# A change to a kernel

A Trainium2 kernel in raw Bass. Each change is traced through the code before it is run; then its result is given, and at the end why.

## The inputs

From the reference program:

~~~python
kernel_name = 'mk_adaln_d1_jaxref_r8_479349'
_drawn_inputs = setup_inputs
def setup_inputs(seed: int=0):
    np.random.seed(seed)
    _w = jnp.asarray
    def _L0_attn_setup():
        import jax, jax.numpy as jnp
        import numpy as np
        B, S, H = (4, 256, 256)
        key = jax.random.key(seed)
        k1, k2, k3 = jax.random.split(key, 3)
        xav_qkv = float(np.sqrt(6.0 / (H + 3 * H)))
        xav_out = float(np.sqrt(6.0 / (H + H)))
        return {'hidden_states': jax.random.normal(k1, (B, S, H), dtype=jnp.float32), 'w_qkv': jax.random.uniform(k2, (3 * H, H), minval=-xav_qkv, maxval=xav_qkv, dtype=jnp.float32), 'b_qkv': jnp.zeros((3 * H,), dtype=jnp.float32), 'w_out': jax.random.uniform(k3, (H, H), minval=-xav_out, maxval=xav_out, dtype=jnp.float32), 'b_out': jnp.zeros((H,), dtype=jnp.float32)}
    _L0_attn_in = _L0_attn_setup()
    def _L0_ffn_setup():
        import jax, jax.numpy as jnp
        import numpy as np
        GROUP_SIZE = 64
        def ternary_quant(w_fp32, g=GROUP_SIZE):
            w = w_fp32.astype(jnp.bfloat16)
            w_g = w.reshape(-1, g)
            scale = jnp.clip(jnp.mean(jnp.abs(w_g), axis=-1, keepdims=True), 1e-08, None)
            q = jnp.clip(jnp.round(w_g / scale), -1, 1)
            w_hat = (q * scale).reshape(w.shape)
            return w + jax.lax.stop_gradient(w_hat - w)
        def rms_norm(x):
            eps = jnp.finfo(x.dtype).eps.astype(jnp.float32)
            xf = x.astype(jnp.float32)
            inv = jax.lax.rsqrt(jnp.mean(xf * xf, axis=-1, keepdims=True) + eps)
            return (xf * inv).astype(x.dtype)
        key = jax.random.key(seed)
        k1, k2, k3 = jax.random.split(key, 3)
        B, S, D = (2, 256, 256)
        H = 4 * D
        x = jax.random.normal(k1, (B, S, D), dtype=jnp.float32).astype(jnp.bfloat16)
        w_gate_up = jax.random.normal(k2, (2 * H, D), dtype=jnp.float32) * 0.02
        w_proj = jax.random.normal(k3, (D, H), dtype=jnp.float32) * 0.02
        return {'x': x, 'w_gate_up': w_gate_up, 'w_proj': w_proj}
    _L0_ffn_in = _L0_ffn_setup()
    _L0_c = _w((lambda *s: np.random.randn(*s).astype(np.float32) * 0.05)(2, 256))
    _L0_wmod = _w((lambda *s: np.random.randn(*s).astype(np.float32) * 0.05)(256, 6 * 256) * 256 ** (-0.5))
    _d = {'L0_attn_hidden_states': _L0_attn_in['hidden_states'], 'L0_attn_w_qkv': _L0_attn_in['w_qkv'], 'L0_attn_b_qkv': _L0_attn_in['b_qkv'], 'L0_attn_w_out': _L0_attn_in['w_out'], 'L0_attn_b_out': _L0_attn_in['b_out'], 'L0_ffn_w_gate_up': _L0_ffn_in['w_gate_up'], 'L0_ffn_w_proj': _L0_ffn_in['w_proj'], 'L0_c': _L0_c, 'L0_wmod': _L0_wmod}
    _x0 = _d['L0_attn_hidden_states']
    _d['L0_attn_hidden_states'] = jax.random.normal(jax.random.fold_in(jax.random.key(seed), 1), (2, 512, 256), dtype=_x0.dtype)
    del _x0
    return _d
def setup_inputs(seed=0):
    import zlib
    import numpy as np
    out = dict(_drawn_inputs(seed))
    spreads = {'L0_attn_b_qkv': (0.0, 0.333), 'L0_attn_b_out': (0.0, 0.338)}
    factors = {}
    for name, (base, spread) in spreads.items():
        noise = np.random.default_rng([zlib.crc32(name.encode()), seed]).standard_normal(out[name].shape)
        drawn = base * np.exp(spread * noise) if base else spread * noise
        out[name] = jnp.asarray(drawn.astype(out[name].dtype))
    for name, factor in factors.items():
        out[name] = (out[name] * factor).astype(out[name].dtype)
    return out
~~~

## The kernel

This version passes the check below. Parts that the changes do not touch are left out, as marked.

~~~python
import concourse.bass as bass
from concourse import mybir
from contextlib import ExitStack
F32 = mybir.dt.float32
F32R = mybir.dt.float32r
BF16 = mybir.dt.bfloat16
FP16 = mybir.dt.float16
ALU = mybir.AluOpType
ACT = mybir.ActivationFunctionType
AX = mybir.AxisListType
P = 128
B, S, D = 2, 512, 256
HID = 4 * D
TB = S // P
NT = B * TB
DC = D // P
HT = HID // P
GROUP = 64
CH = 1024
NG = CH // GROUP
GU_CHUNKS = 2 * HID * D // (P * CH)
PR_CHUNKS = D * HID // (P * CH)
NCH = GU_CHUNKS + PR_CHUNKS
CT = HT // PR_CHUNKS
STAGE = 4
WARM = [7, 3]
SCALE = 1.0 / 16.0
LN_EPS = 1e-5
RMS_EPS = 2.0 ** -23
MIN_SCALE = 1.0011717677116394e-08
MAGIC = 1.5 * 2.0 ** 23
SPLIT = 1.0 + 2.0 ** -9
SA, CA, GA, SB, CB, GB = range(6)
RATIO_STEPS = 5
QORDER = [0, 2, 1, 3, 4, 5]
BLOCKS = [(0, 0), (1, 0), (0, 1), (1, 1)]
HIDDEN = [(c, b, t) for c, b in BLOCKS for t in range(CT)]
W_T_AFTER = [2, 3, 5, 7]
MODB_AT = 1
GB_AT = 3
Z2T_AFTER = 6
QUANT_AT = [[(1, 5), (2, 0)], [(2, 1), (2, 2), (2, 3)], [(2, 4), (2, 5), (3, 0)], [(3, 1), (3, 2), (3, 3)],
            [(3, 4), (3, 5), (4, 0)], [(4, 1), (4, 2), (4, 3)], [(4, 4), (4, 5), (5, 0), (5, 1)],
            [(5, 2), (5, 3), (5, 4)], [(5, 5)]]
W_T_AFTER_HIDDEN = [4, 11]
MS0_AFTER = 13
_ORDER = [
    ("cols", 6), ("A", 0), ("vecs", 1), ("modA", 6), ("woT", 7), ("zT", 0, 0, 4), ("zT", 0, 1, 5),
    ("M", 0), ("modG", 6), ("T", 0, 0, 2), ("T", 0, 1, 3), ("cbo", 6), ("gaB", 4), ("V", 0, 6), ("V", 1, 7),
    ("zT", 1, 0, 4), ("zT", 1, 1, 5), ("S", 0, 0), ("S", 1, 1), ("V", 2, 6), ("V", 3, 7),
    ("T", 1, 0, 2), ("T", 1, 1, 3), ("gcbB", 4), ("V", 4, 6), ("V", 5, 7), ("V", 6, 6), ("V", 7, 7),
]
for _m in range(NT + 1):
    if _m < NT:
        _ORDER.append(("PT", _m, 2 + _m % 2))
    if _m + 2 < NT:
        _ORDER.append(("S", _m + 2, _m % 2))
    if _m >= 1:
        _ORDER.append(("PV", _m - 1, 7 - _m % 2))
    if _m == MODB_AT:
        _ORDER.append(("modB", 4))
    if _m == GB_AT:
        _ORDER.append(("gbB", 4))
    if _m in W_T_AFTER:
        _ORDER.append(("wT", QORDER[W_T_AFTER.index(_m)], 4 + _m % 2))
    if _m == Z2T_AFTER:
        _ORDER += [("z2T", 0, 0, 4), ("z2T", 0, 1, 5)]
for _u in range(len(HIDDEN)):
    _ORDER += [("gate", _u, _u % 2), ("up", _u, 2 + _u % 2)]
    if _u == 2:
        _ORDER += [("z2T", 1, 0, 4), ("z2T", 1, 1, 5)]
    if _u in W_T_AFTER_HIDDEN:
        _ORDER.append(("wT", QORDER[len(W_T_AFTER) + W_T_AFTER_HIDDEN.index(_u)], 4 + _u % 2))
    if _u == MS0_AFTER:
        _ORDER.append(("ms", 0, 4))
for _n in range(NT):
    _ORDER.append(("Y", _n, 6 + _n % 2))
    if _n == 1:
        _ORDER.append(("ms", 1, 5))
USES, BEFORE, _last = {}, {}, {}
for _u in _ORDER:
    _bank, _use = _u[-1], _u[:-1]
    USES[_use] = (_bank, sum(1 for _b, _ in USES.values() if _b == _bank))
    if _bank in _last:
        BEFORE[_use] = _last[_bank]
    _last[_bank] = _use
def build(nc, x_d, wqkv_d, bqkv_d, wout_d, bout_d, wgu_d, wpr_d, c_d, wmod_d, out_d):
    ctx = ExitStack()
    with ctx:
        attention = ExitStack()
        def sb(name, shape, dt=F32, scope=ctx):
            return scope.enter_context(nc.sbuf_tensor(name, shape, dt))
        def sem(name):
            return ctx.enter_context(nc.semaphore(name))
        x = sb("x", [P, NT, D])
        z = sb("z", [P, NT, D])
        ident = sb("ident", [P, P])
        identb = sb("identb", [P, P], BF16)
# ... lines 99 to 113 left out
        gcbB = sb("gcbB_sb", [P, B, D])
        gbB = sb("gbB_sb", [P, B, D])
        uk = sb("uk", [P, DC])
        bqr = sb("bqr", [P, 2, P])
# ... lines 118 to 139 left out
        wq = sb("wq", [P, NCH, CH], BF16)
        gsum = sb("gsum", [P, NCH, NG])
        gscale = sb("gscale", [P, NCH, NG], BF16)
        ginv = sb("ginv", [P, NCH, NG])
        quant = sb("quant", [P, 2, CH], FP16)
        absw = sb("absw", [P, CH], BF16)
# ... lines 146 to 172 left out
        bank = [ctx.enter_context(nc.psum_tensor(f"bank{k}", [P, 512], F32)) for k in range(8)]
# ... lines 174 to 194 left out
        s_modA = sem("s_modA")
        s_modB = sem("s_modB")
        s_Ahi = sem("s_Ahi")
        s_A = sem("s_A")
# ... lines 199 to 222 left out
        s_ratio = [sem(f"s_ratio{k}") for k in range(2)]
        s_gsum = sem("s_gsum")
        s_scaleB = sem("s_scaleB")
        s_what = sem("s_what")
# ... lines 227 to 237 left out
        def written(eng, *use):
            k, n = USES[use]
            eng.wait_ge(bank_written[k], n + 1)
            return bank[k]
        def reader_done(name, *at):
            if name in ("S", "PT", "PV", "V", "gate", "up", "Y", "ms"):
                return {"S": s_prob, "PT": s_probT, "PV": s_res, "V": s_V, "gate": s_sg, "up": s_g,
                        "Y": s_y, "ms": s_msq}[name], at[0] + 1
            if name in ("zT", "T", "z2T"):
                return s_T if name == "T" else s_h, DC * (at[0] + (B if name == "z2T" else 0)) + at[1] + 1
            if name == "wT":
                return s_wT, QORDER.index(at[0]) + 1
            return {"cols": (s_cols, 1), "modA": (s_mod, 1), "modG": (s_mod, 2), "modB": (s_mod, 3), "A": (s_A, 1),
                    "woT": (s_woT, 1), "vecs": (s_vecs, 1), "M": (s_M, 1), "cbo": (s_cbo, 1),
                    "gaB": (s_B, 1), "gcbB": (s_B, 2), "gbB": (s_B, 3)}[name]
        def added(u):
            return sum(1 for c, b, t in HIDDEN[:u + 1] if c * CT + t)
        block = ctx.enter_context(nc.Block())
        @block.sync
        def _(sp):
            x_v = x_d.rearrange("b (p i) d -> b p (i d)", p=P)
            wmod_v = wmod_d.rearrange("(p k) n -> p k n", p=P)
            wqkv_v = wqkv_d.rearrange("(m p j) d -> p m (j d)", m=3, p=P)
            wqkv_s = wqkv[:, :, :, :].rearrange("p m j d -> p m (j d)")
            def load_x(b):
                for half in range(2):
                    i = TB // 2 * half
                    sp.dma_start(x[:, b * TB + i:b * TB + i + 2, :].rearrange("p i d -> p (i d)"),
                                 x_v[b, :, i * D:(i + 2) * D]).then_inc(d_x[2 * b + half], 16)
            sp.dma_start(rows[0:2, :], c_d).then_inc(d_rows, 16)
            sp.dma_start(rows[2:5, :], bqkv_d.rearrange("(r d) -> r d", r=3)).then_inc(d_rows, 16)
            sp.dma_start(rows[5:6, :], bout_d.rearrange("(r d) -> r d", r=1)).then_inc(d_rows, 16)
            sp.dma_start(wqkv_s[:, 0:2, :], wqkv_v[:, 0:2, :]).then_inc(d_wqk, 16)
            load_x(0)
            sp.dma_start(wmod[:, :, 0:2 * D], wmod_v[:, :, 0:2 * D]).then_inc(d_modA, 16)
            sp.dma_start(wout[:, :, :], wout_d.rearrange("(o p) d -> p o d", p=P)).then_inc(d_wout, 16)
            sp.dma_start(wmod[:, :, 2 * D:3 * D], wmod_v[:, :, 2 * D:3 * D]).then_inc(d_modG, 16)
            sp.dma_start(wqkv_s[:, 2, :], wqkv_v[:, 2, :]).then_inc(d_wv, 16)
            load_x(1)
            gu_v = wgu_d.rearrange("(c p t) d -> c p (t d)", p=P, t=CT)
            pr_v = wpr_d.rearrange("(o p) h -> o p h", p=P)
            for k, c in enumerate(QORDER):
                if k == 2:
                    sp.dma_start(wmod[:, :, 3 * D:6 * D], wmod_v[:, :, 3 * D:6 * D]).then_inc(d_modB, 16)
                if k >= STAGE:
                    sp.wait_ge(s_cast, k - STAGE + 1)
                src = gu_v[c] if c < GU_CHUNKS else pr_v[c - GU_CHUNKS]
                sp.dma_start(raw[:, k % STAGE, :], src).then_inc(d_w[k], 16)
            out_v = out_d.rearrange("b (p i) d -> b p (i d)", p=P)
            for n in range(0, NT, 2):
                sp.wait_ge(s_out, n + 2)
                b, i = n // TB, n % TB
                sp.dma_start(out_v[b, :, i * D:(i + 2) * D],
                             x[:, n:n + 2, :].rearrange("p i d -> p (i d)")).then_inc(d_out, 16)
            sp.wait_ge(d_out, 16 * NT // 2)
        @block.gpsimd
        def _(pool):
# ... lines 295 to 303 left out
            def link(ins):
                chain[0] += 1
                ins.then_inc(s_pool, 1)
                pool.wait_ge(s_pool, chain[0])
            pool.wait_ge(s_const, 3)
            def rstd_of(b):
                t = slice(b * TB, b * TB + TB)
                pool.wait_ge(s_mv, b + 1)
                link(pool.tensor_scalar(ve[:, t], mv[:, t, 1], LN_EPS, None, ALU.add))
                pool.tensor_tensor(rstd[:, t], ve[:, t], nhalf[:, t], ALU.pow).then_inc(s_rstd, 1)
            def add_bias(n):
                pool.wait_ge(s_B, 2)
                pool.wait_ge(s_z, n + 1)
                pool.tensor_tensor(x[:, n, :], x[:, n, :], gcbB[:, n // TB, :], ALU.add).then_inc(s_xb, 1)
            def rstd2_of(n):
                pool.wait_ge(s_mv2, n + 1)
                link(pool.tensor_scalar(ve2[:, n:n + 1], mv2[:, n, 1:2], LN_EPS, None, ALU.add))
                pool.tensor_tensor(rstd2[:, n:n + 1], ve2[:, n:n + 1], nhalf[:, n:n + 1],
                                   ALU.pow).then_inc(s_rstd2, 1)
            def rms_of(b):
                t = slice(b * TB, b * TB + TB)
                pool.wait_ge(s_msq, b + 1)
                pool.tensor_tensor(rms[:, t], msq[:, t], nhalf[:, t], ALU.pow).then_inc(s_rms, 1)
            def straight_through(k, step):
                w, t = wq[:, QORDER[k], :], what[:, k % 2, :]
                if step == 0:
                    pool.wait_ge(s_what, k + 1)
                    pool.tensor_tensor(t, t, w, ALU.subtract).then_inc(s_tern, 1)
                else:
                    pool.wait_ge(s_tern, 2 * k + 1)
                    pool.tensor_tensor(w, w, t, ALU.add).then_inc(s_tern, 1)
            def values_lo(n):
                pool.wait_ge(s_V, n + 1)
                pool.wait_ge(s_Vhi, n + 1)
                pool.tensor_tensor(Vlo[:, n, :], z[:, n, :], Vhi[:, n, :].bitcast(F32),
                                   ALU.subtract).then_inc(s_Vlo, 1)
            def input_lo(use):
                for dc in range(DC):
                    pool.wait_ge(s_hi, DC * use + dc + 1)
                    pool.tensor_tensor(hlo[:, dc, use % B, :], h32[:, dc, :], hhi[:, dc, use % B, :].bitcast(F32),
                                       ALU.subtract).then_inc(s_lo, 1)
            rstd_of(0)
            input_lo(0)
            rstd_of(1)
            values_lo(0)
            values_lo(1)
            input_lo(1)
            values_lo(2)
            values_lo(3)
            straight_through(0, 0)
            straight_through(0, 1)
            add_bias(0)
            add_bias(1)
            for n in range(TB, NT):
                values_lo(n)
            straight_through(1, 0)
            straight_through(1, 1)
            for n in range(NT):
                if n + 2 < NT:
                    add_bias(n + 2)
                rstd2_of(n)
                if n == Z2T_AFTER - 1:
                    input_lo(B)
                if n in (2, 4, 6, 7):
                    k = {2: 2, 4: 3, 6: 4, 7: 5}[n]
                    straight_through(k, 0)
                    straight_through(k, 1)
            for u, (c, b, t) in enumerate(HIDDEN):
                if u == 4:
                    input_lo(B + 1)
                if c * CT + t == 0:
                    continue
                pool.wait_ge(s_sq, u + 1)
                ins = pool.tensor_tensor(acc[:, b, :], acc[:, b, :], sq[:, u % 2, :], ALU.add)
                ins.then_inc(s_acc, 1)
                pool.wait_ge(s_acc, added(u))
                if u == MS0_AFTER + 1:
                    rms_of(0)
            rms_of(1)
        @block.scalar
        def _(act):
            act.wait_ge(s_cols, 1)
            act.activation(ec[:, :, :], cols[:, 0, :, 0:2], ACT.Exp, scale=-1.0).then_inc(s_ec, 1)
            def input_chunk(name, b, dc, shift):
                use = DC * (b + (B if name == "z2T" else 0)) + dc
                ps = written(act, name, b, dc)
                if b == 0 and dc == 0:
                    act.wait_ge(s_modA if name == "zT" else s_modB, 1)
                if use >= DC:
                    act.wait_ge(s_lo, use - DC + 1)
                act.activation(h32[:, dc, :], ps[:, :], ACT.Identity, bias=modc[:, shift, dc, b:b + 1],
                               scale=modc[:, shift + 1, dc, b:b + 1]).then_inc(s_h, 1)
                act.wait_ge(s_h, use + 1)
                act.activation(hhi[:, dc, b, :], h32[:, dc, :], ACT.Copy).then_inc(s_hi, 1)
            def t_hi(b, dc):
                ps = written(act, "T", b, dc)
                if b == 0 and dc == 0:
                    act.wait_ge(s_vecs, 1)
                act.activation(Thi[:, dc, b, :], ps[:, :], ACT.Identity, bias=uk[:, dc:dc + 1]).then_inc(s_Thi, 1)
            def v_hi(n):
                act.wait_ge(s_V, n + 1)
                act.activation(Vhi[:, n, :], z[:, n, :], ACT.Copy).then_inc(s_Vhi, 1)
            def spread(name, dst):
                ps = written(act, name)
                ins = act.activation(dst[:, :, :].rearrange("p b d -> p (b d)"), ps[:, :], ACT.Copy)
                ins.then_inc(s_B, 1)
            def exponentials(n):
                ps = written(act, "S", n)
                act.wait_ge(s_nb, n + 1)
                if n >= 2:
                    written(act, "PT", n - 2)
                ins = act.activation(prob[:, n % 2, :], ps[:, :], ACT.Exp, bias=nbias[:, n:n + 1],
                                     scale=SCALE, accum_out=rsum[:, n:n + 1])
                ins.then_inc(s_prob, 1)
            def prob_t(n):
                ps = written(act, "PT", n)
                if n >= 2:
                    written(act, "PV", n - 2)
                    act.wait_ge(s_probT, n - 1)
                act.activation(PThi[:, n % 2, :], ps[:, :], ACT.Copy).then_inc(s_PThi, 1)
            def cast(k):
                act.wait_ge(d_w[k], 16)
                act.activation(wq[:, QORDER[k], :], raw[:, k % STAGE, :], ACT.Copy).then_inc(s_cast, 1)
            def magnitudes(k):
                c = QORDER[k]
                act.wait_ge(s_cast, k + 1)
                if k:
                    act.wait_ge(s_gsum, k)
                for g in range(NG):
                    cols_g = slice(g * GROUP, (g + 1) * GROUP)
                    ins = act.activation(absw[:, cols_g], wq[:, c, cols_g], ACT.Abs, accum_out=gsum[:, c, g:g + 1])
                ins.then_inc(s_gsum, 1)
            def spread_scales(k):
                act.wait_ge(s_ratio[k % 2], RATIO_STEPS * (k // 2) + 1)
                if k >= 2:
                    act.wait_ge(s_what, k - 1)
                act.activation(scaleB[:, k % 2, :].rearrange("p (g n) -> p g n", n=GROUP),
                               gscale[:, QORDER[k], :].unsqueeze(2).to_broadcast([P, NG, GROUP]),
                               ACT.Copy).then_inc(s_scaleB, 1)
            def w_t(c):
                ps = written(act, "wT", c)[:, :].bitcast(BF16)
                if c < GU_CHUNKS:
                    dst = wguT[:, c, :, :, :].rearrange("p d t h -> p (d t h)")
                    ins = act.activation(dst, ps, ACT.Copy)
                else:
                    oc = c - GU_CHUNKS
                    ins = act.activation(wprT[:, :, oc * P:(oc + 1) * P],
                                         ps.rearrange("p (h o) -> p h o", h=HT), ACT.Copy)
                ins.then_inc(s_wT, 1)
            ps = written(act, "A")
            act.activation(Ahi[:, :, :].rearrange("p c e -> p (c e)"), ps[:, :], ACT.Copy).then_inc(s_Ahi, 1)
            ps = written(act, "woT")
            act.activation(woT[:, :, :].rearrange("p j o -> p (j o)"), ps[:, :], ACT.Copy).then_inc(s_woT, 1)
            input_chunk("zT", 0, 0, SA)
            input_chunk("zT", 0, 1, SA)
            cast(0)
            ps = written(act, "M")
            act.activation(Mhi[:, :, 0:D], ps[:, :].rearrange("p (c o) -> p c o", c=DC), ACT.Copy).then_inc(s_Mhi, 1)
            t_hi(0, 0)
            t_hi(0, 1)
            magnitudes(0)
            spread("gaB", gaB)
            v_hi(0)
            v_hi(1)
            input_chunk("zT", 1, 0, SA)
            input_chunk("zT", 1, 1, SA)
            cast(1)
            exponentials(0)
            v_hi(2)
            v_hi(3)
            exponentials(1)
            spread_scales(0)
            t_hi(1, 0)
            magnitudes(1)
            t_hi(1, 1)
            spread("gcbB", gcbB)
            spread_scales(1)
            for n in range(TB, NT):
                v_hi(n)
            cast(2)
            magnitudes(2)
            for m in range(NT + 1):
                if m < NT:
                    prob_t(m)
                if m + 2 < NT:
                    exponentials(m + 2)
                if m + 3 < NCH:
                    cast(m + 3)
                if m in (1, 3, 5, 7):
                    spread_scales(2 + m // 2)
                if m in (0, 2, 4):
                    magnitudes(3 + m // 2)
                if m - 1 == GB_AT:
                    spread("gbB", gbB)
                if m - 1 in W_T_AFTER:
                    w_t(QORDER[W_T_AFTER.index(m - 1)])
                if m - 1 == Z2T_AFTER:
                    input_chunk("z2T", 0, 0, SB)
                    input_chunk("z2T", 0, 1, SB)
            def silu(u):
                ps = written(act, "gate", u)
                if u >= 2:
                    act.wait_ge(s_g, u - 1)
                ins = act.activation(sg[:, u % 2, :], ps[:, :], ACT.Silu)
                ins.then_inc(s_sg, 1)
            def halves(u):
                c, b, t = HIDDEN[u]
                act.wait_ge(s_g, u + 1)
                act.activation(ghi[:, b, c * CT + t, :], g32[:, u % 2, :], ACT.Copy).then_inc(s_ghi, 1)
                if c * CT + t == 0:
                    dst = acc[:, b, :]
                else:
                    dst = sq[:, u % 2, :]
                    if u >= 3:
                        act.wait_ge(s_acc, added(u - 2))
                act.activation(dst, g32[:, u % 2, :], ACT.Square).then_inc(s_sq, 1)
            silu(0)
            for u in range(1, len(HIDDEN) + 1):
                if u - 2 in W_T_AFTER_HIDDEN:
                    w_t(QORDER[len(W_T_AFTER) + W_T_AFTER_HIDDEN.index(u - 2)])
                if u < len(HIDDEN):
                    silu(u)
                if u == 3:
                    input_chunk("z2T", 1, 0, SB)
                    input_chunk("z2T", 1, 1, SB)
                halves(u - 1)
        @block.vector
        def _(dve):
            chain = [0]
            def mark(ins):
                chain[0] += 1
                ins.then_inc(s_dve, 1)
                return chain[0]
            def link(ins):
                dve.wait_ge(s_dve, mark(ins))
            def stats_of(b):
                for i in range(TB):
                    n = b * TB + i
                    if i % 2 == 0:
                        dve.wait_ge(d_x[2 * b + i // 2], 16)
                    last = dve.bn_stats(stats[:, n, :], x[:, n, :])
                link(last)
                for n in range(b * TB, b * TB + TB):
                    last = dve.bn_aggr(mv[:, n, :], stats[:, n, :])
                last.then_inc(s_mv, 1)
            def normalise(b):
                dve.wait_ge(s_rstd, b + 1)
                for n in range(b * TB, b * TB + TB):
                    dve.tensor_scalar(z[:, n, :], x[:, n, :], mv[:, n, 0:1], rstd[:, n:n + 1],
                                      ALU.subtract, ALU.mult).then_inc(s_z, 1)
            def gate(j):
                link(dve.scalar_tensor_tensor(gabs[:, :, :], modc[:, j, :, :], -1.0, modc[:, j, :, :],
                                              ALU.mult, ALU.max))
                link(dve.tensor_scalar(gabs[:, :, :], gabs[:, :, :], 0.25, None, ALU.max))
                link(dve.tensor_scalar(gsgn[:, :, :], modc[:, j, :, :], 0.0, 2.0, ALU.is_ge, ALU.mult))
                link(dve.scalar_tensor_tensor(modc[:, j, :, :], gsgn[:, :, :], -1.0, gabs[:, :, :],
                                              ALU.add, ALU.mult))
            def diagonals(dst, src):
                for b in range(B):
                    for oc in range(DC):
                        last = dve.tensor_scalar(dst[:, b * DC + oc, :], ident[:, :], src[:, oc, b:b + 1],
                                                 None, ALU.mult)
                last.then_inc(s_diag, 1)
            def values(n):
                ps = written(dve, "V", n)
                if n == 0:
                    dve.wait_ge(s_B, 1)
                dve.tensor_scalar(cqs[:, n:n + 1], ps[:, D:D + 1], bqbk[:, 0:1], SCALE, ALU.add, ALU.mult)
                dve.tensor_tensor(z[:, n, :], ps[:, 0:D], gaB[:, n // TB, :], ALU.mult).then_inc(s_V, 1)
            def row_maximum(n):
                ps = written(dve, "S", n)
                return mark(dve.reduce_max(rowmax[:, n:n + 1], ps[:, :], AX.X))
            def maximum(n, ready):
                dve.wait_ge(s_dve, ready)
                return mark(dve.tensor_scalar(smax[:, n:n + 1], rowmax[:, n:n + 1], SCALE, cqs[:, n:n + 1],
                                              ALU.mult, ALU.add))
            def bias(n, ready):
                dve.wait_ge(s_dve, ready)
                dve.tensor_scalar(nbias[:, n:n + 1], smax[:, n:n + 1], -1.0, cqs[:, n:n + 1],
                                  ALU.mult, ALU.add).then_inc(s_nb, 1)
            def prob_lo(n):
                ps = written(dve, "PT", n)
                dve.wait_ge(s_PThi, n + 1)
                if n >= 2:
                    written(dve, "PV", n - 2)
                dve.tensor_tensor(PTlo[:, n % 2, :], ps[:, :], PThi[:, n % 2, :].bitcast(F32),
                                  ALU.subtract).then_inc(s_probT, 1)
            def t_lo(b, dc):
                ps = written(dve, "T", b, dc)
                dve.wait_ge(s_Thi, DC * b + dc + 1)
                dve.scalar_tensor_tensor(Tlo[:, dc, b, :], ps[:, :], uk[:, dc:dc + 1],
                                         Thi[:, dc, b, :].bitcast(F32), ALU.add, ALU.subtract).then_inc(s_T, 1)
            def inverse_sum(n):
                dve.wait_ge(s_prob, n + 1)
                return mark(dve.reciprocal(rinv[:, n:n + 1], rsum[:, n:n + 1]))
            def residual(n, ready):
                dve.wait_ge(s_dve, ready)
                ps = written(dve, "PV", n)
                dve.wait_ge(s_xb, n + 1)
                dve.scalar_tensor_tensor(x[:, n, :], ps[:, 0:D], rinv[:, n:n + 1], x[:, n, :],
                                         ALU.mult, ALU.add).then_inc(s_res, 1)
            def normalise2(n):
                dve.wait_ge(s_rstd2, n + 1)
                dve.wait_ge(s_Vlo, n + 1)
                dve.tensor_scalar(z[:, n, :], x[:, n, :], mv2[:, n, 0:1], rstd2[:, n:n + 1],
                                  ALU.subtract, ALU.mult).then_inc(s_z2, 1)
            def each_of(v, c):
                return v[:, c, :].unsqueeze(2).to_broadcast([P, NG, GROUP])
            def groups(v):
                return v.rearrange("p (g n) -> p g n", n=GROUP)
            def quantise(k, step):
                c, q = QORDER[k], quant[:, k % 2, :]
                if step == 0:
                    dve.wait_ge(s_gsum, k + 1)
                else:
                    dve.wait_ge(s_ratio[k % 2], RATIO_STEPS * (k // 2) + step)
                if step == 2 and k >= 2:
                    dve.wait_ge(s_what, k - 1)
                if step == 0:
                    ins = dve.tensor_scalar(gscale[:, c, :], gsum[:, c, :], 1.0 / GROUP, MIN_SCALE,
                                            ALU.mult, ALU.max)
                elif step == 1:
                    ins = dve.reciprocal(ginv[:, c, :], gscale[:, c, :])
                elif step == 2:
                    ins = dve.scalar_tensor_tensor(groups(q), groups(wq[:, c, :]), 1.0 / SPLIT,
                                                   each_of(ginv, c), ALU.mult, ALU.mult)
                elif step == 3:
                    ins = dve.tensor_scalar(q, q, MAGIC, MAGIC, ALU.add, ALU.subtract)
                elif step == 4:
                    ins = dve.tensor_scalar(q, q, 1.0, -1.0, ALU.min, ALU.max)
                else:
                    dve.wait_ge(s_scaleB, k + 1)
                    if k >= 2:
                        dve.wait_ge(s_tern, 2 * (k - 1))
                    ins = dve.tensor_tensor(what[:, k % 2, :], q, scaleB[:, k % 2, :], ALU.mult)
                ins.then_inc(s_ratio[k % 2] if step < RATIO_STEPS else s_what, 1)
            def modulation(part, first, last, ready=None):
                ps = written(dve, ("modA", "modG", "modB")[part])
                ins = dve.tensor_copy(modc[:, first:last, :, :].rearrange("p j c b -> p (j c b)"),
                                      ps[:, 0:(last - first) * DC * B])
                ins.then_inc(s_mod, 1)
                dve.wait_ge(s_mod, part + 1)
                if ready is not None:
                    slot = first + 1
                    dve.tensor_scalar(modc[:, slot, :, :], modc[:, slot, :, :], 1.0, None, ALU.add)\
                       .then_inc(ready, 1)
            ps = written(dve, "cols")
            ins = dve.tensor_copy(cols[:, :, :, :].rearrange("p a k r -> p (a k r)"), ps[:, 0:24])
            ins.then_inc(s_cols, 1)
# ... lines 653 to 669 left out
            dve.tensor_tensor(Mlo[:, :, D:D + 2], wqbk, Mhi[:, :, D:D + 2].bitcast(F32),
                              ALU.subtract).then_inc(s_vecs, 1)
            modulation(0, SA, CA + 1, s_modA)
            normalise(0)
            stats_of(1)
            ps = written(dve, "M")
            dve.wait_ge(s_Mhi, 1)
            dve.tensor_tensor(Mlo[:, :, 0:D], ps[:, :].rearrange("p (c o) -> p c o", c=DC),
                              Mhi[:, :, 0:D].bitcast(F32), ALU.subtract).then_inc(s_M, 1)
            modulation(1, GA, GA + 1)
            gate(GA)
            diagonals(diag, modc[:, GA, :, :])
            normalise(1)
            t_lo(0, 0)
            t_lo(0, 1)
            ps = written(dve, "cbo")
            dve.tensor_tensor(cbo[:, :], ps[:, 0:DC], cols[:, 1, :, 5], ALU.add).then_inc(s_cbo, 1)
            quantise(0, 0)
            values(0)
            quantise(0, 1)
            values(1)
            quantise(0, 2)
            top = row_maximum(0)
            quantise(0, 3)
            top = maximum(0, top)
            quantise(0, 4)
            bias(0, top)
            top = row_maximum(1)
            values(2)
            top = maximum(1, top)
            values(3)
            bias(1, top)
            dve.wait_ge(s_cbo, 1)
            for oc in range(DC):
                last = dve.tensor_scalar(gcb[:, oc, :], modc[:, GA, oc, :], cbo[:, oc:oc + 1], None, ALU.mult)
            link(last)
            diagonals(diag2, gcb[:, :, :])
            quantise(0, 5)
            t_lo(1, 0)
            quantise(1, 0)
            t_lo(1, 1)
            quantise(1, 1)
            values(4)
            values(5)
            quantise(1, 2)
            values(6)
            values(7)
            quantise(1, 3)
            quantise(1, 4)
            for m in range(NT + 1):
                pieces = QUANT_AT[m]
                if m < NT:
                    prob_lo(m)
                if m + 2 < NT:
                    top = row_maximum(m + 2)
                if m >= 1:
                    inverse = inverse_sum(m - 1)
                if m + 2 < NT:
                    top = maximum(m + 2, top)
                if m >= 2:
                    normalise2(m - 2)
                if m + 2 < NT:
                    bias(m + 2, top)
                if m >= 1:
                    residual(m - 1, inverse)
                for k, step in pieces[0:1]:
                    quantise(k, step)
                if m >= 1:
                    dve.wait_ge(s_res, m)
                    squares = mark(dve.bn_stats(stats2[:, m - 1, :], x[:, m - 1, :]))
                for k, step in pieces[1:2]:
                    quantise(k, step)
                if m >= 1:
                    dve.wait_ge(s_dve, squares)
                    dve.bn_aggr(mv2[:, m - 1, :], stats2[:, m - 1, :]).then_inc(s_mv2, 1)
                if m - 1 == MODB_AT:
                    modulation(2, SB, GB + 1, s_modB)
                    gate(GB)
                    dve.wait_ge(s_B, 1)
                    diagonals(diag, modc[:, GB, :, :])
                for k, step in pieces[2:]:
                    quantise(k, step)
            normalise2(NT - 1)
            def product(u):
                ps = written(dve, "up", u)
                dve.wait_ge(s_sg, u + 1)
                if u >= 2:
                    dve.wait_ge(s_ghi, u - 1)
                    dve.wait_ge(s_sq, u - 1)
                    dve.wait_ge(s_glo, u - 1)
                ins = dve.tensor_tensor(g32[:, u % 2, :], ps[:, :], sg[:, u % 2, :], ALU.mult)
                ins.then_inc(s_g, 1)
            def rest(u):
                c, b, t = HIDDEN[u]
                dve.wait_ge(s_ghi, u + 1)
                dve.tensor_tensor(glo[:, b, c * CT + t, :], g32[:, u % 2, :],
                                  ghi[:, b, c * CT + t, :].bitcast(F32), ALU.subtract).then_inc(s_glo, 1)
            def mean_squares(b):
                ps = written(dve, "ms", b)
                dve.tensor_scalar(msq[:, b * TB:b * TB + TB], ps[:, 0:TB], 1.0 / HID, RMS_EPS,
                                  ALU.mult, ALU.add).then_inc(s_msq, 1)
            product(0)
            for u in range(1, len(HIDDEN) + 1):
                if u < len(HIDDEN):
                    product(u)
                rest(u - 1)
                if u == MS0_AFTER + 1:
                    mean_squares(0)
            for n in range(NT):
                b = n // TB
                ps = written(dve, "Y", n)
                if n % TB == 0:
                    dve.wait_ge(s_rms, b + 1)
                dve.scalar_tensor_tensor(y[:, n % 2, :], ps[:, 0:D], rms[:, n:n + 1], gbB[:, b, :],
                                         ALU.mult, ALU.mult).then_inc(s_y, 1)
                if n == 1:
                    mean_squares(1)
                dve.wait_ge(s_y, n + 1)
                dve.tensor_tensor(x[:, n, :], x[:, n, :], y[:, n % 2, :], ALU.add).then_inc(s_out, 1)
        @block.tensor
        def _(pe):
            def take(*use):
                k, n = USES[use]
                if n:
                    pe.wait_ge(*reader_done(*BEFORE[use]))
                return bank[k]
            def done(ins, *use):
                ins.then_inc(bank_written[USES[use][0]], 1)
            def z_t(name, b, dc, ready):
                ps = take(name, b, dc)
                for i in range(TB):
                    pe.wait_ge(ready, b * TB + i + 1)
                    ins = pe.transpose(ps[:, i * P:(i + 1) * P], z[:, b * TB + i, dc * P:(dc + 1) * P],
                                       ident[:, :])
                done(ins, name, b, dc)
            def modulation(name, first, last):
                ps = take(name)
                for s in range((last - first) * DC):
                    col = first * D + s * P
                    for k in range(2):
                        ins = pe.matmul(ps[:, s * B:s * B + B], wmod[:, k, col:col + P], sc[:, k, :],
                                        start=(k == 0), stop=(k == 1))
                done(ins, name)
            def split_product(out, halves, steps, upper=None, lower=None):
                if upper:
                    pe.wait_ge(*upper)
                for h, g in ((0, 0), (0, 1), (1, 0)):
                    if h + g == 1 and h == 0 and lower:
                        pe.wait_ge(*lower)
                    for k in range(steps):
                        a, b = halves(k)
                        ins = pe.matmul(out, a[h], b[g], start=(k == h == g == 0), stop=(h == 1 and k == steps - 1))
                return ins
            def q_keys(b, ec_):
                ps = take("T", b, ec_)
                done(split_product(
                    ps[:, :], lambda dc: ([a[:, dc, ec_ * P:(ec_ + 1) * P] for a in (Ahi, Alo)],
                                          [h[:, dc, b, :] for h in (hhi, hlo)]),
                    DC, (s_hi, DC * (b + 1)), (s_lo, DC * (b + 1))), "T", b, ec_)
            def values(n):
                b, i = n // TB, n % TB
                ps = take("V", n)
                done(split_product(
                    ps[:, 0:D + 2], lambda dc: ([h[:, dc, b, i * P:(i + 1) * P] for h in (hhi, hlo)],
                                                [m[:, dc, :] for m in (Mhi, Mlo)]), DC), "V", n)
            def spread(name, src, k):
                ps = take(name)
                pe.wait_ge(s_diag, k)
                ins = pe.matmul(ps[:, :], ones[:, :], src[:, :, :].rearrange("p s q -> p (s q)"),
                                start=True, stop=True)
                done(ins, name)
            def scores(n):
                b, i = n // TB, n % TB
                ps = take("S", n)
                done(split_product(
                    ps[:, :], lambda dc: ([t[:, dc, b, i * P:(i + 1) * P] for t in (Thi, Tlo)],
                                          [h[:, dc, b, :] for h in (hhi, hlo)]),
                    DC, (s_Thi, DC * (b + 1)), (s_T, DC * (b + 1))), "S", n)
            def prob_t(n):
                ps = take("PT", n)
                pe.wait_ge(s_prob, n + 1)
                for k in range(TB):
                    ins = pe.transpose(ps[:, k * P:(k + 1) * P], prob[:, n % 2, k * P:(k + 1) * P], ident[:, :])
                done(ins, "PT", n)
            def context(n):
                b = n // TB
                ps = take("PV", n)
                pe.wait_ge(s_Vhi, TB * (b + 1))
                pe.wait_ge(s_Vlo, TB * (b + 1))
                done(split_product(
                    ps[:, 0:D], lambda k: ([p[:, n % 2, k * P:(k + 1) * P] for p in (PThi, PTlo)],
                                           [v[:, b * TB + k, :] for v in (Vhi, Vlo)]),
                    TB, (s_PThi, n + 1), (s_probT, n + 1)), "PV", n)
            def w_t(c):
                ps = take("wT", c)[:, :].bitcast(BF16)
                pe.wait_ge(s_tern, 2 * (QORDER.index(c) + 1))
                for j in range(CH // P):
                    if c < GU_CHUNKS:
                        dc, t = j // CT, j % CT
                        src = wq[:, c, t * D + dc * P:t * D + (dc + 1) * P]
                    else:
                        half, t = j // CT, j % CT
                        src = wq[:, c, half * P * CT + t:(half + 1) * P * CT:CT]
                    ins = pe.transpose(ps[:, j * P:(j + 1) * P], src, identb[:, :])
                done(ins, "wT", c)
            pe.wait_ge(s_const, 2)
            def warm(n):
                for _ in range(n):
                    pe.matmul(bank[0][:, 0:P], ones[:, :], ones[:, :], start=True, stop=True)
# ... lines 879 to 907 left out
            pe.wait_ge(d_modA, 16)
            modulation("modA", SA, CA + 1)
            ps = take("woT")
            pe.wait_ge(d_wout, 16)
# ... lines 912 to 926 left out
            pe.wait_ge(d_modG, 16)
            modulation("modG", GA, GA + 1)
            pe.wait_ge(s_A, 1)
            q_keys(0, 0)
# ... lines 931 to 953 left out
            for m in range(NT + 1):
# ... lines 955 to 958 left out
                if m >= 1:
                    context(m - 1)
                if m == MODB_AT:
                    pe.wait_ge(d_modB, 16)
                    modulation("modB", SB, GB + 1)
                if m == GB_AT:
                    spread("gbB", diag, 3)
                if m in W_T_AFTER:
                    w_t(QORDER[W_T_AFTER.index(m)])
                if m == Z2T_AFTER:
                    z_t("z2T", 0, 0, s_z2)
                    z_t("z2T", 0, 1, s_z2)
            def hidden(name, u, c, b, t):
                ps = take(name, u)
                for dc in range(DC):
                    for h, half in enumerate((hhi, hlo)):
                        ins = pe.matmul(ps[:, :], wguT[:, c, dc, t, :], half[:, dc, b, :],
                                        start=(dc == 0 and h == 0), stop=(dc == DC - 1 and h == 1))
                done(ins, name, u)
            last_of = [max(u for u, h in enumerate(HIDDEN) if h[1] == b) for b in range(B)]
            def squares(b):
                ps = take("ms", b)
                pe.wait_ge(s_acc, added(last_of[b]))
                for i in range(TB):
                    ins = pe.matmul(ps[:, i:i + 1], acc[:, b, i * P:(i + 1) * P], ones[:, 0:1],
                                    start=True, stop=True)
                done(ins, "ms", b)
            for u, (c, b, t) in enumerate(HIDDEN):
# ... lines 987 to 993 left out
                if u == 2:
                    z_t("z2T", 1, 0, s_z2)
                    z_t("z2T", 1, 1, s_z2)
                if u in W_T_AFTER_HIDDEN:
                    w_t(QORDER[len(W_T_AFTER) + W_T_AFTER_HIDDEN.index(u)])
                if u == MS0_AFTER:
                    squares(0)
            pe.wait_ge(s_wT, NCH)
            for n in range(NT):
# ... lines 1003 to 1006 left out
                for ht in range(HT):
                    for h, half in enumerate((ghi, glo)):
                        ins = pe.matmul(ps[:, 0:D], half[:, b, ht, i * P:(i + 1) * P], wprT[:, ht, :],
                                        start=(ht == 0 and h == 0), stop=(ht == HT - 1 and h == 1))
                done(ins, "Y", n)
                if n == 1:
                    squares(1)
_INS = ["L0_attn_hidden_states", "L0_attn_w_qkv", "L0_attn_b_qkv", "L0_attn_w_out", "L0_attn_b_out",
        "L0_ffn_w_gate_up", "L0_ffn_w_proj", "L0_c", "L0_wmod"]
_OUT = ((B, S, D), "float32")
def kernel(**inputs):
# ... lines 1018 to 1023 left out
    for name in _INS:
        a = _np.ascontiguousarray(inputs[name])
        arrays[f"in_{name}"] = a
        args.append(nc.dram_tensor(f"in_{name}", a.shape, _mybir.dt.from_np(a.dtype), kind="ExternalInput").ap())
    out = nc.dram_tensor("out", _OUT[0], _mybir.dt.from_np(_np.dtype(_OUT[1])), kind="ExternalOutput").ap()
# ... lines 1029 to 1032 left out
~~~

## The check

Each version is built for the chip and then run in the instruction-level simulator with its race detector on. The run must end, and the outputs must be finite and agree with the reference within bounds. A version can fail by a data race, a semaphore race, a deadlock, NaN or inf, wrong values, a read of memory that it has not written, or a refusal by the build. The simulator fills memory that was never written with NaN and refuses most reads of bytes that still belong to an earlier tile. The race detector takes semaphore waits and drains, with what follows from them, as order. Queue order serves between TensorE's matmuls and transposes, except in the row-tile case below; on another engine it does not order a compute instruction's write after an earlier compute instruction's read, whatever the distance. It also counts as data races, when nothing orders them, two engines on one PSUM bank and 32-partition quadrant, reads included; two matmuls from different row tiles of one tiling mode into one bank and quadrant; and two Pool instructions in which different Q7 cores both read or both write the same 16 partitions, the cores being counted from each operand's start partition. A wait on an engine's compute instruction covers its earlier compute instructions. Most reads of SBUF or PSUM bytes last written under another tensor's name are refused, padding included.

## Change 1, to the kernel above

~~~diff
--- before.py
+++ after.py
@@ -35,14 +35,14 @@
 QORDER = [0, 2, 1, 3, 4, 5]
 BLOCKS = [(0, 0), (1, 0), (0, 1), (1, 1)]
 HIDDEN = [(c, b, t) for c, b in BLOCKS for t in range(CT)]
-W_T_AFTER = [2, 3, 5, 7]
+W_T_AFTER = [2, 4, 5, 8]
 MODB_AT = 1
 GB_AT = 3
 Z2T_AFTER = 6
-QUANT_AT = [[(1, 5), (2, 0)], [(2, 1), (2, 2), (2, 3)], [(2, 4), (2, 5), (3, 0)], [(3, 1), (3, 2), (3, 3)],
-            [(3, 4), (3, 5), (4, 0)], [(4, 1), (4, 2), (4, 3)], [(4, 4), (4, 5), (5, 0), (5, 1)],
-            [(5, 2), (5, 3), (5, 4)], [(5, 5)]]
-W_T_AFTER_HIDDEN = [4, 11]
+QUANT_AT = [[(1, 3), (1, 4), (1, 5)], [], [(2, 0), (2, 1), (2, 2)], [(2, 3), (2, 4), (2, 5)],
+            [(3, 0), (3, 1), (3, 2)], [(3, 3), (3, 4), (3, 5)], [(4, 0), (4, 1), (4, 2)],
+            [(4, 3), (4, 4), (4, 5)], [(5, 0), (5, 1)]]
+W_T_AFTER_HIDDEN = [6, 13]
 MS0_AFTER = 13
 _ORDER = [
     ("cols", 6), ("A", 0), ("vecs", 1), ("modA", 6), ("woT", 7), ("zT", 0, 0, 4), ("zT", 0, 1, 5),
@@ -58,9 +58,9 @@
     if _m >= 1:
         _ORDER.append(("PV", _m - 1, 7 - _m % 2))
     if _m == MODB_AT:
-        _ORDER.append(("modB", 4))
+        _ORDER.append(("modB", 5))
     if _m == GB_AT:
-        _ORDER.append(("gbB", 4))
+        _ORDER.append(("gbB", 5))
     if _m in W_T_AFTER:
         _ORDER.append(("wT", QORDER[W_T_AFTER.index(_m)], 4 + _m % 2))
     if _m == Z2T_AFTER:
@@ -364,13 +364,15 @@
                 rstd2_of(n)
                 if n == Z2T_AFTER - 1:
                     input_lo(B)
-                if n in (2, 4, 6, 7):
-                    k = {2: 2, 4: 3, 6: 4, 7: 5}[n]
+                if n in (3, 5, 7):
+                    k = {3: 2, 5: 3, 7: 4}[n]
                     straight_through(k, 0)
                     straight_through(k, 1)
             for u, (c, b, t) in enumerate(HIDDEN):
                 if u == 4:
                     input_lo(B + 1)
+                if u in (6, 8):
+                    straight_through(5, u // 8)
                 if c * CT + t == 0:
                     continue
                 pool.wait_ge(s_sq, u + 1)
@@ -424,12 +426,12 @@
             def cast(k):
                 act.wait_ge(d_w[k], 16)
                 act.activation(wq[:, QORDER[k], :], raw[:, k % STAGE, :], ACT.Copy).then_inc(s_cast, 1)
-            def magnitudes(k):
+            def magnitudes(k, half):
                 c = QORDER[k]
                 act.wait_ge(s_cast, k + 1)
                 if k:
-                    act.wait_ge(s_gsum, k)
-                for g in range(NG):
+                    act.wait_ge(s_gsum, 2 * k + half - 1)
+                for g in range(NG // 2 * half, NG // 2 * (half + 1)):
                     cols_g = slice(g * GROUP, (g + 1) * GROUP)
                     ins = act.activation(absw[:, cols_g], wq[:, c, cols_g], ACT.Abs, accum_out=gsum[:, c, g:g + 1])
                 ins.then_inc(s_gsum, 1)
@@ -461,42 +463,44 @@
             act.activation(Mhi[:, :, 0:D], ps[:, :].rearrange("p (c o) -> p c o", c=DC), ACT.Copy).then_inc(s_Mhi, 1)
             t_hi(0, 0)
             t_hi(0, 1)
-            magnitudes(0)
+            magnitudes(0, 0)
             spread("gaB", gaB)
+            magnitudes(0, 1)
             v_hi(0)
             v_hi(1)
             input_chunk("zT", 1, 0, SA)
             input_chunk("zT", 1, 1, SA)
-            cast(1)
             exponentials(0)
             v_hi(2)
             v_hi(3)
             exponentials(1)
+            cast(1)
+            t_hi(1, 0)
+            magnitudes(1, 0)
+            t_hi(1, 1)
             spread_scales(0)
-            t_hi(1, 0)
-            magnitudes(1)
-            t_hi(1, 1)
             spread("gcbB", gcbB)
-            spread_scales(1)
-            for n in range(TB, NT):
-                v_hi(n)
+            v_hi(4)
+            v_hi(5)
+            magnitudes(1, 1)
+            v_hi(6)
+            v_hi(7)
             cast(2)
-            magnitudes(2)
             for m in range(NT + 1):
                 if m < NT:
                     prob_t(m)
+                if m - 1 in W_T_AFTER:
+                    w_t(QORDER[W_T_AFTER.index(m - 1)])
+                if m < NT:
+                    magnitudes(2 + m // 2, m % 2)
                 if m + 2 < NT:
                     exponentials(m + 2)
+                if m % 2 and m // 2 < 4:
+                    spread_scales(1 + m // 2)
                 if m + 3 < NCH:
                     cast(m + 3)
-                if m in (1, 3, 5, 7):
-                    spread_scales(2 + m // 2)
-                if m in (0, 2, 4):
-                    magnitudes(3 + m // 2)
                 if m - 1 == GB_AT:
                     spread("gbB", gbB)
-                if m - 1 in W_T_AFTER:
-                    w_t(QORDER[W_T_AFTER.index(m - 1)])
                 if m - 1 == Z2T_AFTER:
                     input_chunk("z2T", 0, 0, SB)
                     input_chunk("z2T", 0, 1, SB)
@@ -517,6 +521,7 @@
                     if u >= 3:
                         act.wait_ge(s_acc, added(u - 2))
                 act.activation(dst, g32[:, u % 2, :], ACT.Square).then_inc(s_sq, 1)
+            w_t(QORDER[3])
             silu(0)
             for u in range(1, len(HIDDEN) + 1):
                 if u - 2 in W_T_AFTER_HIDDEN:
@@ -527,6 +532,8 @@
                     input_chunk("z2T", 1, 0, SB)
                     input_chunk("z2T", 1, 1, SB)
                 halves(u - 1)
+                if u == 2:
+                    spread_scales(5)
         @block.vector
         def _(dve):
             chain = [0]
@@ -614,7 +621,7 @@
             def quantise(k, step):
                 c, q = QORDER[k], quant[:, k % 2, :]
                 if step == 0:
-                    dve.wait_ge(s_gsum, k + 1)
+                    dve.wait_ge(s_gsum, 2 * (k + 1))
                 else:
                     dve.wait_ge(s_ratio[k % 2], RATIO_STEPS * (k // 2) + step)
                 if step == 2 and k >= 2:
@@ -706,16 +713,14 @@
             diagonals(diag2, gcb[:, :, :])
             quantise(0, 5)
             t_lo(1, 0)
-            quantise(1, 0)
             t_lo(1, 1)
-            quantise(1, 1)
             values(4)
             values(5)
-            quantise(1, 2)
             values(6)
             values(7)
-            quantise(1, 3)
-            quantise(1, 4)
+            quantise(1, 0)
+            quantise(1, 1)
+            quantise(1, 2)
             for m in range(NT + 1):
                 pieces = QUANT_AT[m]
                 if m < NT:
@@ -728,6 +733,8 @@
                     top = maximum(m + 2, top)
                 if m >= 2:
                     normalise2(m - 2)
+                if m - 1 == MODB_AT:
+                    modulation(2, SB, GB + 1, s_modB)
                 if m + 2 < NT:
                     bias(m + 2, top)
                 if m >= 1:
@@ -743,7 +750,6 @@
                     dve.wait_ge(s_dve, squares)
                     dve.bn_aggr(mv2[:, m - 1, :], stats2[:, m - 1, :]).then_inc(s_mv2, 1)
                 if m - 1 == MODB_AT:
-                    modulation(2, SB, GB + 1, s_modB)
                     gate(GB)
                     dve.wait_ge(s_B, 1)
                     diagonals(diag, modc[:, GB, :, :])
@@ -773,6 +779,8 @@
                 if u < len(HIDDEN):
                     product(u)
                 rest(u - 1)
+                if 2 <= u <= 5:
+                    quantise(5, u)
                 if u == MS0_AFTER + 1:
                     mean_squares(0)
             for n in range(NT):
~~~

### Trace

1. The diff, hunk by hunk.
- Constants: `W_T_AFTER` becomes [2, 4, 5, 8], `QUANT_AT` is reshaped and `W_T_AFTER_HIDDEN` becomes [6, 13]. These set the weight transposes (banks 4 and 5) and the DVE quantise steps.
- `_ORDER`: `modB` and `gbB` move from bank 4 to bank 5.
- Pool: chunks 2, 3, 4 go through `straight_through` at n = 3, 5, 7. Chunk 5 goes at u = 6 and 8.
- ACT: `magnitudes` splits in two, each half incrementing `s_gsum` (absw, gsum).
- ACT prologue: `cast(1)`, `t_hi`, `spread_scales(0)` and `v_hi` are reordered. `spread_scales(1)` and `magnitudes(2)` are removed.
- ACT loop: `w_t` and a half of `magnitudes` now precede `exponentials`. `spread_scales(1 + m // 2)` follows it at odd m.
- ACT tail: `w_t(QORDER[3])` goes before `silu(0)`, and `spread_scales(5)` comes after `halves(1)`.
- DVE: step 0 waits `s_gsum` 2(k+1). Chunk 1's steps 0 to 2 move after `values(7)`. `modulation(2, ...)` moves before `bias`. Chunk 5's steps 2 to 5 move to u = 2..5.

2. Sizes. GU_CHUNKS = 2·1024·256/(128·1024) = 4, PR_CHUNKS = 2, NCH = 6, CT = 4, NT = 8, and `HIDDEN` has 16 entries.

3. Banks. Bank 4 now runs gcbB, wT#0 (m=2), wT#1 (m=4), z2T(0,0) (m=6), wT#3 (m=8), z2T(1,0), wT#4 (u=6), ms 0 (u=13). Bank 5 runs zT(1,1), modB, gbB, wT#2 (m=5), z2T(0,1), z2T(1,1), wT#5 (u=13), ms 1. Does `take` wait for the right reader? modB waits `s_h` ≥ 2·1+1+1 = 4, gbB waits `s_mod` 3, wT#2 waits `s_B` 3, and wT#3 waits `s_h` 2·2+0+1 = 5. Each comes from `reader_done(*BEFORE[use])`, which follows the new table, and the printed PE loop issues in table order. This closes.

4. Halved magnitudes. Half (k, half) raises `s_gsum` to 2k+half+1. It reuses the absw columns of (k-1, half), whose increment is number 2k+half-1, and that is exactly the value waited for. (1,0) waits 1, (1,1) waits 2, (5,1) waits 10. (0,0) and (0,1) write disjoint columns, so k = 0 needs no wait. DVE waits 2, 4, ..., 12, which means both halves. Counts agree.

5. Does `quantise(0, 0)` hang now that `magnitudes(0, 1)` sits behind `spread("gaB", gaB)`? gaB on PE needs `s_diag` 1. DVE issues `diagonals(diag, modc[:, GA, :, :])` before `normalise(1)`, so well before `quantise(0, 0)`. gaB's bank needs `s_h` 1, from ACT's earlier `input_chunk`. cbo ahead of it needs `s_mod` 2, also earlier on DVE. No cycle in what is printed; PE lines 931 to 953 are left out.

6. `quantise(0, 5)` waits `s_scaleB` 1. ACT reaches `spread_scales(0)` after `exponentials(1)` (`s_nb` 2), `t_hi(1, 0)`, `magnitudes(1, 0)` and `t_hi(1, 1)`. `bias(1, top)` precedes `quantise(0, 5)` on DVE. T(1,0) and T(1,1) need `s_T` 1 and 2 (earlier `t_lo`), `s_hi` 4 and `s_lo` 4. Pool's `input_lo(1)` is ahead of its `straight_through(0, 0)`. V2 and V3 need `s_V` 1 and 2, also earlier. This one proceeds.

7. `quantise(1, 0)` waits `s_gsum` 4, from `magnitudes(1, 1)`, which follows `v_hi(4)` and `v_hi(5)`. `v_hi(5)` waits `s_V` 6. DVE now issues `values(4)` to `values(7)` first, and `quantise(1, 0)` after them. Fine. Steps 1 and 2 only need `s_ratio[1]` 1 and 2.

8. Now `spread_scales(1)`: where does it run, and who needs it? Its prologue call is gone. In the ACT loop `if m % 2 and m // 2 < 4: spread_scales(1 + m // 2)` first fires at m = 1, giving k = 1. The ACT sequence is:
- m=0: `prob_t(0)`, `magnitudes(2, 0)`, `exponentials(2)`, `cast(3)`.
- m=1: `prob_t(1)`, `magnitudes(2, 1)`, `exponentials(3)`, then `spread_scales(1)`.

9. The DVE sequence at m = 0: `prob_lo(0)`, `row_maximum(2)`, `maximum(2)`, `bias(2)`, then `QUANT_AT[0]` = [(1,3), (1,4), (1,5)]. `pieces[0:1]` issues (1,3), `pieces[1:2]` issues (1,4) and `pieces[2:]` issues (1,5). Steps 3 and 4 wait `s_ratio[1]` 3 and 4 and pass. Step 5 runs `dve.wait_ge(s_scaleB, k + 1)`, that is `s_scaleB` ≥ 2. Only `spread_scales` increments `s_scaleB`, and so far only k = 0 has, so the value is 1.

10. What does ACT need to reach `spread_scales(1)`? `exponentials(3)` has `act.wait_ge(s_nb, n + 1)` = 4. `s_nb` is incremented only in `bias`, and at that point `bias(0)`, `bias(1)` and `bias(2)` give 3. `bias(3)` is issued by DVE at m = 1 (m + 2 = 3), after all of m = 0's pieces. DVE therefore holds at `s_scaleB` ≥ 2 with `bias(3)` behind it, while ACT holds at `s_nb` ≥ 4 with `spread_scales(1)` behind it. Each queue runs its waits in program order, so neither advances.

11. Can anything else free it? PE and Pool touch neither semaphore. Is `exponentials(3)` really ahead of the spread? The loop text keeps `if m + 2 < NT: exponentials(m + 2)` immediately before the added spread line, and 3 < 8. The cycle stands.

12. The same question for later chunks. (2,5) is in `QUANT_AT[3]`. `spread_scales(2)` runs at ACT m = 3 behind `exponentials(5)`, which needs `bias(5)`, issued at DVE m = 3 before its pieces. (3,5) at m = 5 pairs with `bias(7)` the same way, and (4,5) at m = 7 has no exponentials ahead. Only chunk 1 is a trip early: `QUANT_AT[1]` is empty while (1,5) sits at 0.

13. Remaining places, briefly. Moved `modulation(2, ...)` at m = 2 precedes `gate(GB)`, and its `s_mod` wait is inside the function. `spread_scales(5)` after `halves(1)` needs `s_ratio[0 or 1]` = `s_ratio[1]` ≥ 11, given by (5,0) at m = 8. `quantise(5, 5)` at u = 5 follows `product(5)`. ACT only needs `s_g` 2 and 3 by then, so no cycle there. `w_t(QORDER[3])` pairs with PE at m = 8. `straight_through(5, 0)` at u = 6 waits `s_what` 6, raised by DVE at u = 5. None of these is reached before the stall.

14. Weighing. The DVE and ACT cycle at the start of the attention loop holds on every schedule, and no race or bad read turned up in the printed code leading to it. The forecast is that the run stops with DVE waiting on `s_scaleB` 2 and ACT waiting on `s_nb` 4: a deadlock.

Verdict before the run: it deadlocks (chance of passing: 3 in 100).

### Result

The version deadlocked.

~~~text
DeadlockException: Deadlock detected!
simulate(): machine quiescent with 24 timeline(s) still parked — deadlock:
  core 0 I-145: parked on SemWait { wait: SyncWait { sync_type: semaphore, id: 172, ant_name: Some("s_what"), wait_mode: sem_ge_imm, wait_value: Some(2), wait_reg: None }, receive_overhead_ns: 35 }
  core 0 I-1543: parked on SemWait { wait: SyncWait { sync_type: semaphore, id: 163, ant_name: Some("s_probT"), wait_mode: sem_ge_imm, wait_value: Some(2), wait_reg: None }, receive_overhead_ns: 29 }
  core 0 I-410: parked on SemWait { wait: SyncWait { sync_type: semaphore, id: 160, ant_name: Some("s_nb"), wait_mode: sem_ge_imm, wait_value: Some(4), wait_reg: None }, receive_overhead_ns: 4 }
[cut]
~~~

## Trying a fix

Step 10 found this. In the message, which is cut, `s_nb` 4 is ACT's wait in `exponentials(3)`, and `s_what` 2 is Pool's in `straight_through(1, 0)`, behind the unissued product of `quantise(1, 5)`. A repair must put (1, 5) after `bias(3)`; the empty `QUANT_AT[1]` does that and keeps ACT's order.

~~~diff
--- before.py
+++ after.py
@@ -40,5 +40,5 @@
 GB_AT = 3
 Z2T_AFTER = 6
-QUANT_AT = [[(1, 3), (1, 4), (1, 5)], [], [(2, 0), (2, 1), (2, 2)], [(2, 3), (2, 4), (2, 5)],
+QUANT_AT = [[(1, 3), (1, 4)], [(1, 5)], [(2, 0), (2, 1), (2, 2)], [(2, 3), (2, 4), (2, 5)],
             [(3, 0), (3, 1), (3, 2)], [(3, 3), (3, 4), (3, 5)], [(4, 0), (4, 1), (4, 2)],
             [(4, 3), (4, 4), (4, 5)], [(5, 0), (5, 1)]]
~~~

At m = 1 DVE issues `bias(3)` before (1, 5), so `exponentials(3)` and then `spread_scales(1)` can run and `s_scaleB` reaches 2. `residual(0)` needs `s_xb` 1, which Pool raises before its `s_what` 2 wait. Step numbers and counts stay the same. Chunks 2 to 5 trace through without a cycle. What remains is a second fault hidden by the stall, in the bank moves or in left-out PE lines, so passing is likely but not certain. Chance of passing: 87 in 100.

The patched version passed the check.

The run confirms that with (1, 5) in `QUANT_AT[1]` the program ends with right values; the patched version was not run on a chip. The patch cures the fault: `bias(3)` now precedes the wait for the second spread. It gives up only the place of chunk 1's last product, one trip later. Likely, since PE lines are left out, placing the spread ahead of `exponentials(m + 2)` on ACT would serve too. The sentence above that a repair must put (1, 5) after `bias(3)` is therefore too strong: that is needed only while ACT's order is kept.

## Why change 1 failed

The deciding rule comes from the code: waits in each engine block take effect in program order, so a producer call must not stand behind a wait that only the consumer's later work can satisfy. Before the change, `spread_scales(1)` in ACT's prologue protected `quantise(1, 5)`: it ran ahead of the whole attention loop.

A chip would hang too, since the Trainium skill's page on debugging hangs lists unsatisfiable semaphore waits as a cause.

The trace in hindsight. The forecast was right, and by the real cause. Steps 8 to 10 decided it. The message confirms ACT's half; DVE's half is not in the printed part and is inferred from the code; Pool's wait for `s_what` 2 and the pass of the patched version fit it.

Step 13 is false in "ACT only needs `s_g` 2 and 3 by then": up to `spread_scales(5)`, `halves(0)` and `silu(2)` wait for 1 and `halves(1)` waits for 2. The conclusion there stands.

Steps 3 and 5 rest partly on left-out PE lines. The pass of the patched version settles the doubts on banks 4 and 5, the halved `s_gsum` counts and chunk 5's late steps, for the simulator only.

To carry over. When a software-pipelined loop is rescheduled so that one engine's producer call moves behind another wait, pair each consumer's trip with its producer's trip by number, the first trip above all, and check that whatever the producer's engine must first receive from the consumer's engine is issued there before the consumer's wait.
